# A change to a kernel

A Trainium2 kernel in raw Bass. Each change is traced through the code before it is run; then its result is given, and at the end why.

## The inputs

From the reference program:

~~~python
kernel_name = 'mk_prb_d2_jaxref_r4_8b3d3a'
~~~

The reference program's inputs, by name, type and shape:

~~~text
L0_attn_x: float32 [8, 1024, 256]
L0_attn_Wq: float32 [256, 256]
L0_attn_Wk: float32 [256, 256]
L0_attn_Wv: float32 [256, 256]
L0_attn_Wo: float32 [256, 256]
L0_ffn_W_gate: float32 [256, 8]
L0_ffn_b_gate: float32 [8]
L0_ffn_W1: float32 [8, 256, 256]
L0_ffn_b1: float32 [8, 256]
L0_ffn_W2: float32 [8, 256, 256]
L0_ffn_b2: float32 [8, 256]
L1_attn_Wq: float32 [256, 256]
L1_attn_Wk: float32 [256, 256]
L1_attn_Wv: float32 [256, 256]
L1_attn_Wo: float32 [256, 256]
L1_attn_bo: float32 [256]
L1_ffn_We: float32 [8, 256, 256]
L1_ffn_be: float32 [8, 256]
L1_ffn_Wg: float32 [256, 8]
L1_ffn_bg: float32 [8]
~~~

## The kernel

This version passes the check below. Parts that the changes do not touch are left out, as marked.

~~~python
from contextlib import ExitStack
import concourse.bass as bass
from concourse import mybir
F32 = mybir.dt.float32
BF16 = mybir.dt.bfloat16
ALU = mybir.AluOpType
ACT = mybir.ActivationFunctionType
AX_X = mybir.AxisListType.X
P = 128
BANK = 512
NB, T, D = 8, 1024, 256
H, DH = 16, 16
E = 8
GR = 16
EPS = 1e-5
TINY = 1e-12
LOWEST = -3.0e38
LAYERS = 2
NT = T // P
KD = D // P
GH = 4
NG = H // GH
HS = 32
VW = DH + 1
VROW = H * VW + HS - VW
CH = T // BANK
STACK = 6 * DH
Q_PARTS = (0, 0, 0, 1, 1, 2)
K_PARTS = (0, 1, 2, 0, 1, 0)
MROWS = 2
SROWS = STACK + MROWS
HT = NT // CH
NSETS = CH * NG
UNITS = [(n, k) for n in range(NSETS) for k in range((n // NG + 1) * HT)]
NU = len(UNITS)
FIRST = [next(u for u in range(NU) if UNITS[u][0] == n) for n in range(NSETS)]
LAST = [max(u for u in range(NU) if UNITS[u][0] == n) for n in range(NSETS)]
DRAIN = 4
def pieces_of(n):
    c = n % NSETS // NG
    return [(j, t, a, min(a + BANK, (t + 1) * P)) for a in range(0, (c + 1) * BANK, BANK)
            for j in range(GH) for t in range(c * HT, (c + 1) * HT)]
NPIECES = ([4] * 8 + [0] * 2 + [6, 6, 6, 7, 7] + [5] * 6 + [2] + [5] * 4 + [4] * 3 + [4] * 8 + [0]
           + [4] * 4 + [0] + [4] * 4 + [0])
STREAM = [(n, k) for n in range(2, NSETS + 2) for k in range(len(pieces_of(n)))]
assert len(NPIECES) == NU and sum(NPIECES) == len(STREAM)
TURNS = {}
for n in range(2, NSETS + 2):
    end = 1 + sum(1 for m, _ in STREAM if m <= n)
    TURNS[next(s for s in range(NU) if sum(NPIECES[:s + 1]) >= end - 1) + 1] = n
QUANTA = CH * E * KD
LAG = 3
NHALVES = 2 * QUANTA + LAG
CHUNK_HALVES = QUANTA + LAG
X_FULL = 25
def spread(first, last, count, light):
    n = [1 if s in light else 0 for s in range(first, last + 1)]
    rest, free = count - sum(n), [k for k, a in enumerate(n) if a == 0]
    for m, k in enumerate(free):
        n[k] = (m + 1) * rest // len(free) - m * rest // len(free)
    return n
HALVES = ([0] * 3 + spread(3, X_FULL, CHUNK_HALVES, (3, 4, 5, 6, 7, 8, 9))
          + spread(X_FULL + 1, NU - 1, NHALVES - CHUNK_HALVES, (30, 31, 32, 33, 45)))
assert len(HALVES) == NU and sum(HALVES) == NHALVES and max(HALVES) <= 2
OT0, Y0 = LAST[NG - 1] + 3, X_FULL + 2
LN0, XT0, PROJ0, V0 = Y0 + 1, Y0 + 2, (30, 31, 32, 33), (45, 45, 46, 47)
GATES, GATE_ROWS = (0, 12), (1, 13)
LN1, XT1, PROJ1, V1 = 4, 5, (6, 6, 7, 7), (8, 9, 10, 11)
OT1, Y1 = LAST[NSETS - 1] + 3, LAST[NSETS - 1] + 4
WB_FIRST = (3, 18)
NP = 2 * KD
def now(l, s):
    return [(0, NU + s), (1, s)] if l == 1 and s < DRAIN else [(l, s)]
def unit(l, s):
    return s if l >= 0 and 0 <= s < NU else None
def bundle(l, s):
    if not 0 <= s < NU:
        return []
    a = sum(NPIECES[:s])
    return [(n, k) for n, k in STREAM[a:a + NPIECES[s]] if l >= 0 or n >= NSETS]
def turned(l, s):
    n = TURNS.get(s)
    return n if n is not None and (l >= 0 or n >= NSETS) else None
def halves(l, s):
    a = sum(HALVES[:s])
    return list(range(a, a + HALVES[s])) if l >= 0 and 0 <= s < NU else []
def begun(l, s):
    return [p // 2 for p in halves(l, s) if p % 2 == 1 and p < 2 * QUANTA]
def experts_done(l, s):
    for p in halves(l, s):
        if (p - LAG + 1) % QUANTA == 0 and p >= LAG:
            return (p - LAG) // QUANTA
    return None
def ends_set(s):
    return LAST.index(s) if s in LAST else None
def projections(l, s):
    return ([(1, n, l) for n, at_step in enumerate(PROJ1) if at_step == s and l >= 0]
            + [(0, n, l + 1) for n, at_step in enumerate(PROJ0) if at_step == s])
# ... lines 99 to 106 left out
def is_diag(u):
    n, k = UNITS[u]
    return k >= n // NG * HT
DIAG_NO = {u: n for n, u in enumerate(u for u in range(NU) if is_diag(u))}
NDIAG = len(DIAG_NO)
BEFORE = [(-1, s) for s in range(LN0, NU)]
BODY = [(l, s) for l in range(LAYERS) for s in range(NU + (DRAIN if l == LAYERS - 1 else 0))]
def uses():
    mx, st, begin = {}, {}, {}
    for part in (BEFORE, BODY):
        for l, s in part:
            if s == 0:
                begin[l] = (len(mx), len(st))
            for n, k in bundle(l, s):
                mx[l, "max", n, k] = len(mx)
            if unit(l, s) is not None:
                for j in range(GH):
                    st[l, "unit", s, j] = len(st)
            for r, d in now(l, s):
                if turned(r, d) is not None:
                    mx[r, "turn", turned(r, d)] = len(mx)
                if r >= 0 and ends_set(d - 2) is not None:
                    mx[r, "out", ends_set(d - 2)] = len(mx)
                for c, at_step in enumerate((OT0, OT1)):
# ... lines 131 to 148 left out
MX, ST, BEGIN = uses()
LOOP_MX, LOOP_ST = BEGIN[0]
NMX, NST = len(MX) - LOOP_MX, len(ST) - LOOP_ST
assert LOOP_MX % 2 == LOOP_ST % 2 == NMX % 2 == NST % 2 == 0
NY = 2 * CH
def attention_moe_kernel(nc, A, out):
    ctx = ExitStack()
    with ctx:
        def sb(name, shape, dt=F32):
            return ctx.enter_context(nc.sbuf_tensor(name, shape, dt))
        def sem(name):
            return ctx.enter_context(nc.semaphore(name))
# ... lines 161 to 164 left out
        bg = [sb(f"bg{l}", [P, E]) for l in range(LAYERS)]
# ... lines 166 to 172 left out
        parts = sb("parts", [P, KD, 2, 3, BANK], BF16)
        rest = sb("rest", [P, 2, BANK])
# ... lines 175 to 201 left out
        mT = sb("mT", [MROWS * GH * HT, P], BF16)
        graw = sb("graw", [P, NT, E])
        gs = sb("gs", [P, NT, E])
        gtot = sb("gtot", [P, NT])
        ginv = sb("ginv", [P, NT])
        rank = graw
        gate = sb("gate", [P, NT, GR])
        cgt = sb("cgt", [P, HT, E, E])
        cge = sb("cge", [P, HT, E, E])
        earlier = sb("earlier", [P, E, E])
        qk_dram = nc.dram_tensor("qk_parts", (CH, KD, 2, 3, P, BANK), BF16, kind="Internal").ap()
        gate_dram = nc.dram_tensor("gate_rows", (CH, E, BANK), F32, kind="Internal").ap()
        def bank(name):
            return ctx.enter_context(nc.psum_tensor(name, [P, BANK], F32))
# ... lines 216 to 219 left out
        py = [bank(f"py{n}") for n in range(2)]
        w_attn = [sem(f"w_attn{l}") for l in range(LAYERS)]
# ... lines 222 to 227 left out
        mx_full = sem("mx_full")
        mx_read = sem("mx_read")
        st_full = sem("st_full")
        st_read = sem("st_read")
        parts_ready = sem("parts_ready")
# ... lines 233 to 236 left out
        logits_ready = sem("logits_ready")
        gexp_ready = sem("gexp_ready")
        gate_ready = sem("gate_ready")
# ... lines 240 to 242 left out
        mrow_loaded = sem("mrow_loaded")
# ... lines 244 to 249 left out
        hs_used = sem("hs_used")
        y_read = sem("y_read")
        hi_ready = sem("hi_ready")
        mid_ready = sem("mid_ready")
# ... lines 254 to 258 left out
        def at(i, l, per_round, n):
            return i * (LAYERS * per_round) + (l * per_round + n)
        def apart(eng):
            eng.sem_inc(waits_passed, 1)
        def mx_no(i, *key):
            return i * NMX + MX[key]
        def st_no(i, *key):
            return i * NST + ST[key]
        def mx_done(i, *key):
            return mx_no(i, *key) + 3
        def st_done(i, *key):
            return st_no(i, *key) + 3
        def own_chain(eng, s, per_iter):
            count, before = [0], [0]
            def link(i, ins):
                count[0] += 1
                ins.then_inc(s, 1)
                eng.wait_ge(s, i * per_iter + (before[0] + count[0]))
                apart(eng)
            def enter_loop():
                before[0], count[0] = count[0], 0
            def leave_loop():
                assert count[0] == per_iter, (count, per_iter)
# ... lines 282 to 284 left out
            def load(dst, src, s):
                sp.dma_start(dst, src).then_inc(s, 16)
# ... lines 287 to 394 left out
        def _(pool):
# ... lines 396 to 418 left out
            pool.memset(mrest[:], 0.0).then_inc(consts, 1)
            def deviations(i, l, c):
                ts = slice(c * HT, (c + 1) * HT)
                pool.wait_ge(stat_ready, at(i, l, CH, c + 1))
                apart(pool)
                link(i, pool.tensor_scalar(rstd[:, ts], mv[:, ts, 1], EPS, None, ALU.add))
                pool.tensor_tensor(rstd[:, ts], rstd[:, ts], half[:, 0:HT], ALU.pow).then_inc(rstd_ready, 1)
            def split_maxima(i, l, n):
                pool.wait_ge(mx_read, mx_done(i, l, "max", n, len(pieces_of(n)) - 1))
                apart(pool)
                m = GH * HT
                link(i, pool.tensor_scalar(mrest[:], rmax[:, n % 2], -1.0, None, ALU.mult))
                link(i, pool.tensor_copy(mparts[:, 0:m], mrest[:]))
                link(i, pool.tensor_tensor(mrest[:], mrest[:], mparts[:, 0:m], ALU.subtract))
                pool.tensor_copy(mparts[:, m:2 * m], mrest[:]).then_inc(msplit_ready, 1)
            def spread_gates(i, l, n):
                c = n // E
                if n % E == 0:
                    pool.wait_ge(gate_stored[c], at(i, l, 16, 16))
                    apart(pool)
                last = 2 * (n - 4) + 2 if n >= 4 else 0
                pool.wait_ge(hs_ready, at(i, l, QUANTA, 2 + last))
                apart(pool)
                pool.dma_start(wb[:, n % 4], gate_dram[c, n % E].partition_broadcast(P)
                               ).then_inc(wb_loaded[n % 4], 16)
            def gate_rows(i, l, q):
                c, e, k = q // (E * KD), q // KD % E, q % KD
                n = c * E + e
                pool.wait_ge(wb_loaded[n % 4], at(i, l, 64, 16 * (n // 4 + 1)))
                pool.wait_ge(hs_used, at(i, l, QUANTA, q + 1))
                if l == 0:
                    pool.wait_ge(h_read, i * QUANTA + (q + 2))
                    src = hid[:, q % 2]
                else:
                    src = xnT[:, k, c * BANK:(c + 1) * BANK]
                pool.tensor_tensor(hs[:, (l * QUANTA + q) % 3], src, wb[:, n % 4], ALU.mult).then_inc(hs_ready, 1)
            spread_at = {}
            for l in range(LAYERS):
                for n in range(CH * E):
                    free = 0
                    if n >= 4:
                        free = next(s for s in range(NU) if 2 * (n - 4) + 1 in begun(l, s))
                    spread_at.setdefault((l, max(free, WB_FIRST[n // E])), []).append(n)
            def step(i, l, s):
                for r, d in now(l, s):
                    if turned(r, d) is not None:
                        split_maxima(i, r, turned(r, d))
                for q in begun(l, s):
                    gate_rows(i, l, q)
                for c, n, r in projections(l, s - 1):
                    pool.wait_ge(mid_ready, at(i, r, CH * NP, c * NP + n + 1))
                    pool.tensor_tensor(parts[:, n // 2, n % 2, 2], rest[:, n % 2], parts[:, n // 2, n % 2, 1],
                                       ALU.subtract).then_inc(parts_ready, 1)
                if unit(l, s) is not None and is_diag(s):
                    pool.wait_ge(st_read, st_done(i, l, "unit", s, GH - 1))
                    apart(pool)
                    tri = probs[:, s % 2, :, 0:P]
                    pool.affine_select(out=tri, in_=tri, compare_op=ALU.is_ge, fill=0.0, base=0,
                                       pattern=[[0, GH], [1, P]], channel_multiplier=-1).then_inc(masked, 1)
                if s == LN1 and l >= 0:
                    deviations(i, l, 1)
                if s == LN0:
                    deviations(i, l + 1, 0)
                for n in spread_at.get((l, s), []):
                    spread_gates(i, l, n)
            for l, s in BEFORE:
# ... lines 485 to 491 left out
        def _(act):
            act.wait_ge(consts, 1)
            for col, (s, n) in enumerate(((st_read, 2), (h_read, 1), (o_read, 1))):
                act.activation(graw[:, 0, col:col + 1], half[:, 0:1], ACT.Exp).then_inc(s, n)
            load = lambda dst, src, s: act.dma_start(dst, src).then_inc(s, 16)
            for dst, src in ((w1, A["w1"]), (w2, A["w2"])):
                load(dst[:], src.rearrange("e (k p) n -> p e k n", p=P), w_moe[0])
# ... lines 499 to 505 left out
            load(we[:], A["we"].rearrange("e (k p) n -> p e k n", p=P), w_moe[1])
            def full(i, *key):
                act.wait_ge(st_full, st_no(i, *key) + 1)
                return pst[ST[key] % 2]
            def exponentials(i, l, s, j):
                w = unit_cols(s)[1]
                if j == 0:
                    act.wait_ge(probs_used, at(i, l, NU, s + 1))
                ps = full(i, l, "unit", s, j)
                act.activation(probs[:, s % 2, j, 0:w], ps[:, 0:w], ACT.Exp, scale=DH ** -0.5).then_inc(st_read, 1)
            def hidden(i, l, p):
                if l == 0 and p % 2 == 1 and p < 2 * QUANTA:
                    q = p // 2
                    act.wait_ge(h_full, i * QUANTA + (q + 1))
                    act.wait_ge(hs_ready, at(i, 0, QUANTA, q + 1))
                    act.wait_ge(w_moe[0], 48)
                    act.activation(hid[:, q % 2], ph[:], ACT.Relu,
                                   bias=b1[:, q // KD % E, q % KD:q % KD + 1]).then_inc(h_read, 1)
            def step(i, l, s):
                ps = halves(l, s)
                if unit(l, s) is not None:
                    exponentials(i, l, s, 0)
                for p in ps[:1]:
                    hidden(i, l, p)
                if unit(l, s) is not None:
                    exponentials(i, l, s, 1)
                for p in ps[1:]:
                    hidden(i, l, p)
                for r, d in now(l, s):
                    n = ends_set(d - 1)
                    if r >= 0 and n is not None:
                        act.wait_ge(probs_used, at(i, r, NU, 2 + d))
                        act.activation(oraw[:], po[:], ACT.Copy).then_inc(o_read, 1)
                if l == 1 and s in GATES:
                    c = GATES.index(s)
                    act.wait_ge(logits_ready, i * CH + (c + 1))
                    act.activation(graw[:, c * HT:(c + 1) * HT], gs[:, c * HT:(c + 1) * HT],
                                   ACT.Exp).then_inc(gexp_ready, 1)
                for c, n, r in projections(l, s - 1):
                    act.wait_ge(mx_read, mx_done(i, l, "proj", c, n))
                    act.activation(parts[:, n // 2, n % 2, 1], rest[:, n % 2], ACT.Copy).then_inc(mid_ready, 1)
                if unit(l, s) is not None:
                    exponentials(i, l, s, 2)
                    exponentials(i, l, s, 3)
                for r, d in now(l, s):
                    for c, at_step in enumerate((OT0, OT1)):
                        if r >= 0 and d == at_step:
                            if (r, c) in ((0, 0), (1, 1)):
                                act.wait_ge(stored[1 - c], i * 16 + (1 + 16 * c))
                            for k in range(KD):
                                ps = full(i, r, "oT", c, k)
                                act.activation(attn[:, k], ps[:], ACT.Copy).then_inc(st_read, 1)
                    for c, at_step in enumerate((XT0, XT1)):
                        if d == at_step and (r >= 0 or c == 0):
                            for k in range(KD):
                                ps = full(i, r, "xT", c, k)
                                act.activation(xnT[:, k, c * BANK:(c + 1) * BANK], ps[:],
                                               ACT.Copy).then_inc(st_read, 1)
                    for c, n, r1 in projections(r, d):
                        if (r, c) != (-1, 0):
                            act.wait_ge(qk_stored[n // 2], at(i, r1, CH * 32, c * 32))
                        act.wait_ge(mx_full, mx_no(i, r, "proj", c, n) + 1)
                        act.activation(parts[:, n // 2, n % 2, 0], pmx[MX[r, "proj", c, n] % 2][:],
                                       ACT.Copy).then_inc(hi_ready, 1)
                    for t, _ in value_tiles(r, d):
                        ps = full(i, r, "v", t)
                        dst = v[:, t, 0:H * VW].rearrange("p (h d) -> p h d", d=VW)[:, :, 0:DH]
                        act.activation(dst, ps[:, 0:D].rearrange("p (h d) -> p h d", d=DH), ACT.Copy)
                        act.activation(graw[:, t], ps[:, D:D + E], ACT.Copy).then_inc(st_read, 1)
            for l, s in BEFORE:
                step(0, l, s)
# ... lines 577 to 580 left out
        def _(dve):
# ... lines 582 to 584 left out
            link, enter_loop, leave_loop = own_chain(dve, dve_done, LAYERS * (CH + 5 * CH + 2 * NSETS) + 7 * CH)
            def full(i, *key):
                dve.wait_ge(mx_full, mx_no(i, *key) + 1)
                return pmx[MX[key] % 2]
            def statistics(i, c):
                for t in range(c * HT, (c + 1) * HT):
                    ins = dve.bn_stats(stats[:, t], x[:, t])
                link(i, ins)
                for t in range(c * HT, (c + 1) * HT):
                    ins = dve.bn_aggr(mv[:, t], stats[:, t])
                ins.then_inc(stat_ready, 1)
            def normalise(i, l, c):
                dve.wait_ge(rstd_ready, at(i, l, CH, c + 1))
                for t in range(c * HT, (c + 1) * HT):
                    dve.tensor_scalar(xn[:, t - c * HT], x[:, t], mv[:, t, 0:1], rstd[:, t:t + 1], ALU.subtract,
                                      ALU.mult).then_inc(xn_ready, 1)
            def maximum(i, l, n, k):
                j, t, a, b = pieces_of(n)[k]
                col = j * HT + t % HT
                if k == 0 and (l, n) not in ((-1, NSETS), (-1, NSETS + 1)):
                    dve.wait_ge(msplit_ready, at(i, l, NSETS, n - 1))
                    apart(dve)
                src = full(i, l, "max", n, k)[:, 0:b - a]
                if b < (t + 1) * P:
                    dve.tensor_reduce(rmax0[:, col:col + 1], src, AX_X, ALU.max).then_inc(mx_read, 1)
                else:
                    apart(dve)
                    if a:
                        dve.wait_ge(mx_read, mx_done(i, l, "max", n, k - GH * HT))
                        apart(dve)
                    dve.tensor_tensor_reduce(
                        out=src, in0=src, in1=mask[:, BANK - (b - a):BANK], op0=ALU.add,
                        op1=ALU.max, scale=1.0, scalar=rmax0[:, col:col + 1] if a else LOWEST,
                        accum_out=rmax[:, n % 2, col:col + 1]).then_inc(mx_read, 1)
            def begin_gates(i, l, c):
                ts = slice(c * HT, (c + 1) * HT)
                if c == 0:
                    dve.wait_ge(st_read, i * NST + (BEGIN[l][1] + 2))
                else:
                    dve.wait_ge(st_read, st_done(i, l, "v", NT - 1))
                dve.wait_ge(w_attn[l], 96)
                link(i, dve.tensor_tensor(gs[:, ts], graw[:, ts], bg[l][:].unsqueeze(1).broadcast_to([P, HT, E]),
                                          ALU.add))
                if l == 1:
                    link(i, dve.tensor_reduce(gtot[:, ts], gs[:, ts], AX_X, ALU.max))
                    dve.tensor_tensor(gs[:, ts], gs[:, ts], gtot[:, ts].unsqueeze(2).broadcast_to([P, HT, E]),
                                      ALU.subtract).then_inc(logits_ready, 1)
            def end_gates(i, l, c):
                ts = slice(c * HT, (c + 1) * HT)
                tile_e = lambda a: a[:, ts].unsqueeze(2).broadcast_to([P, HT, E])
                value, picked = gs[:, ts], gate[:, ts, 0:E]
                if l == 1:
                    dve.wait_ge(gexp_ready, i * CH + (c + 1))
                    link(i, dve.tensor_reduce(gtot[:, ts], graw[:, ts], AX_X, ALU.add))
                    link(i, dve.reciprocal(ginv[:, ts], gtot[:, ts]))
                    link(i, dve.tensor_tensor(value, graw[:, ts], tile_e(ginv), ALU.mult))
                other = value.unsqueeze(2).broadcast_to([P, HT, E, E])
                own = value.unsqueeze(3).broadcast_to([P, HT, E, E])
                dve.tensor_tensor(cgt[:], other, own, ALU.is_gt)
                link(i, dve.tensor_tensor(cge[:], other, own, ALU.is_ge))
                link(i, dve.tensor_tensor(cge[:], cge[:], earlier[:].unsqueeze(1).broadcast_to([P, HT, E, E]),
                                          ALU.mult))
                link(i, dve.tensor_tensor(cgt[:], cgt[:], cge[:], ALU.max))
                link(i, dve.tensor_reduce(rank[:, ts], cgt[:], AX_X, ALU.add))
                pick = dve.scalar_tensor_tensor(out=picked, in0=rank[:, ts], scalar=1.5, in1=value,
                                                op0=ALU.is_lt, op1=ALU.mult)
                if l == 1:
                    link(i, pick)
                    link(i, dve.tensor_reduce(gtot[:, ts], picked, AX_X, ALU.add))
                    link(i, dve.reciprocal(ginv[:, ts], gtot[:, ts]))
                    pick = dve.tensor_tensor(picked, picked, tile_e(ginv), ALU.mult)
                pick.then_inc(gate_ready, 1)
            def attention_output(i, l, n):
                g, c = n % NG, n // NG
                if n == NG:
                    dve.wait_ge(st_full, st_no(i, l, "oT", 0, KD - 1) + 1)
                src = full(i, l, "out", n)[:].rearrange("p (t h d) -> p t h d", h=GH, d=HS)
                total = osum[:, n % 2]
                link(i, dve.tensor_scalar(total, src[:, :, :, DH], TINY, None, ALU.max))
                link(i, dve.reciprocal(total, total))
                dst = otok[:, :, g * GH * DH:(g + 1) * GH * DH]
                dve.tensor_tensor(dst.rearrange("p t (h d) -> p t h d", d=DH), src[:, :, :, 0:DH],
                                  total.unsqueeze(3).broadcast_to([P, HT, GH, DH]),
                                  ALU.mult).then_inc(mx_read, 1)
            def add_attention(i, l, c):
                if l == LAYERS - 1:
                    dve.wait_ge(mx_full, mx_no(i, l, "y", 2 * c + 1) + 1)
                for b in range(2 * c, 2 * c + 2):
                    ps = full(i, l, "y", b)
                    rows = slice(2 * b, 2 * b + 2)
                    dst = x[:, rows] if l == 0 else result[:, 2 * b - c * HT:2 * b - c * HT + 2]
                    dve.tensor_tensor(dst.rearrange("p t d -> p (t d)"), ps[:],
                                      x[:, rows].rearrange("p t d -> p (t d)"), ALU.add).then_inc(mx_read, 1)
            def add_experts(i, l, c):
                dve.wait_ge(hs_used, at(i, l, QUANTA, 3 + (c + 1) * E * KD))
                for b in range(2):
                    t = c * HT + b * 2
                    dve.tensor_tensor(x[:, t:t + 2].rearrange("p t d -> p (t d)"), py[b][:],
                                      x[:, t:t + 2].rearrange("p t d -> p (t d)"), ALU.add).then_inc(y_read, 1)
            def step(i, l, s):
                if s == XT0:
                    normalise(i, l + 1, 0)
                if s == XT1 and l >= 0:
                    normalise(i, l, 1)
                if l >= 0 and s in GATES:
                    begin_gates(i, l, GATES.index(s))
                for n, k in bundle(l, s):
                    maximum(i, l, n, k)
                if experts_done(l, s) is not None:
                    add_experts(i, l, experts_done(l, s))
                for r, d in now(l, s):
                    n = turned(r, d)
                    if n is not None:
                        ps = full(i, r, "turn", n)
                        if (r, n) != (-1, NSETS):
                            dve.wait_ge(mrow_loaded, at(i, r, NSETS * 32, 32 * n))
                        dve.tensor_copy(mT[:], ps[:].bitcast(BF16)[0:MROWS * GH * HT, 0:P]).then_inc(mx_read, 1)
                    if r >= 0 and ends_set(d - 2) is not None:
                        attention_output(i, r, ends_set(d - 2))
                    for c, at_step in enumerate((Y0, Y1)):
                        if r >= 0 and d == at_step:
                            add_attention(i, r, c)
                    if r >= 0 and d in GATE_ROWS:
                        c = GATE_ROWS.index(d)
                        ps = full(i, r, "gateT", c)
                        dve.tensor_copy(gateT[0:GR, c * BANK:(c + 1) * BANK], ps[0:GR, :]).then_inc(mx_read, 1)
                    for c, n, r1 in projections(r, d):
                        p = c * NP + n
                        dve.wait_ge(hi_ready, at(i, r1, CH * NP, p + 1))
                        dve.wait_ge(parts_ready, at(i, r1, CH * NP, p + 1))
                        dve.tensor_tensor(rest[:, n % 2], pmx[MX[r, "proj", c, n] % 2][:],
                                          parts[:, n // 2, n % 2, 0], ALU.subtract).then_inc(mx_read, 1)
                if s == LN0:
                    if l == 0:
                        dve.wait_ge(mx_read, mx_done(i, l, "y", 1))
                    else:
                        dve.wait_ge(x_loaded[0], i * 16 + (16 if l < 0 else 32))
                    apart(dve)
                    statistics(i, 0)
                if s == LN1 and l >= 0:
                    if l == 0:
                        dve.wait_ge(x_loaded[1], i * 16 + 16)
                    else:
                        dve.wait_ge(mx_read, mx_done(i, 0, "y", 3))
                    apart(dve)
                    statistics(i, 1)
                if l >= 0 and s in GATES:
                    end_gates(i, l, GATES.index(s))
            for l, s in BEFORE:
                step(0, l, s)
            enter_loop()
# ... lines 736 to 740 left out
        def _(pe):
            pe.wait_ge(consts, 1)
            for b, (s, n) in enumerate(((probs_used, 2), (hs_used, 3))):
                pe.transpose(py[b][:, 0:P], ident[:], ident[:]).then_inc(s, n)
            def mx(i, *key):
                pe.wait_ge(mx_read, mx_no(i, *key) + 1)
                return pmx[MX[key] % 2]
            def st(i, *key):
                pe.wait_ge(st_read, st_no(i, *key) + 1)
                return pst[ST[key] % 2]
            def scores(i, l, s, j):
                if unit(l, s) is None:
                    return
                n, k = UNITS[s]
                a, w = unit_cols(s)
                a %= BANK
                if j == 0 and k == 0:
                    pe.wait_ge(mrow_loaded, at(i, l, NSETS * 32, 32 * (n + 1)))
                ps = st(i, l, "unit", s, j)
                keys = k_first[:, n % NG] if k < HT else k_second[:, n % 2]
                pe.matmul(ps[:, 0:w], keys[0:SROWS, j, k % HT * P:(k % HT + 1) * P],
                          qs[0:SROWS, n % NG, j, a:a + w], start=True, stop=True).then_inc(st_full, 1)
            def maxima(i, l, s, m):
                ps = bundle(l, s)
                if m >= len(ps):
                    return
                n, k = ps[m]
                j, t, a, b = pieces_of(n)[k]
                if k == 0:
                    pe.wait_ge(q_loaded[n % NG], at(i, l, 2 * 96, (n // NG + 1) * 96))
                    if n % NSETS < NG:
                        pe.wait_ge(k_first_loaded[n % NG], at(i, l, 96, (n // NSETS + 1) * 96))
                if k == GH * HT:
                    pe.wait_ge(k_second_loaded[n % 2], at(i, l, 2 * 96, (n % NG // 2 + 1) * 96))
                bk = mx(i, l, "max", n, k)
                keys = k_first[:, n % NG] if a == 0 else k_second[:, n % 2]
                pe.matmul(bk[:, 0:b - a], qs[0:STACK, n % NG, j, t % HT * P:(t % HT + 1) * P],
                          keys[0:STACK, j, 0:b - a], start=True, stop=True).then_inc(mx_full, 1)
            def hidden(i, l, p):
                if l == 0 and p < 2 * QUANTA:
                    q, k = p // 2, p % 2
                    c, e, m = q // (E * KD), q // KD % E, q % KD
                    if k == 0:
                        pe.wait_ge(w_moe[0], 48)
                        pe.wait_ge(h_read, i * QUANTA + (q + 1))
                    mm = pe.matmul(ph[:], w1[:, e, k, m * P:(m + 1) * P],
                                   xnT[:, k, c * BANK:(c + 1) * BANK], start=(k == 0), stop=(k == KD - 1))
                    if k == KD - 1:
                        mm.then_inc(h_full, 1)
            def expert_out(i, l, p, m):
                if p < LAG:
                    return
                q, t = (p - LAG) // 2, (p - LAG) % 2 * 2 + m
                e, k = q // KD % E, q % KD
                c = q // (E * KD)
                first, last = q % (E * KD) == 0, q % (E * KD) == E * KD - 1
                if t == 0:
                    pe.wait_ge(w_moe[l], 48 if l == 0 else 16)
                    pe.wait_ge(hs_ready, at(i, l, QUANTA, 2 + q + 1))
                if first and t % 2 == 0:
                    pe.wait_ge(y_read, at(i, l, NY, 2 * c + t // 2 + 1))
                mm = pe.matmul(py[t // 2][:, t % 2 * D:(t % 2 + 1) * D],
                               hs[:, (l * QUANTA + q) % 3, t * P:(t + 1) * P], (w2 if l == 0 else we)[:, e, k],
                               start=first and t % 2 == 0, stop=last, skip_group_check=True)
                if t == HT - 1:
                    mm.then_inc(hs_used, 1)
# ... lines 807 to 829 left out
            def turn_maxima(i, l, n):
                pe.wait_ge(msplit_ready, at(i, l, NSETS, n + 1))
                bk = mx(i, l, "turn", n)
                apart(pe)
                pe.transpose(bk[:].bitcast(BF16)[0:MROWS * GH * HT, 0:P], mparts[:], identb[:]).then_inc(mx_full, 1)
            def turn_set(i, l, n):
                pe.wait_ge(o_read, at(i, l, NSETS, 1 + n + 1))
                bk = mx(i, l, "out", n)
                for t in range(HT):
                    mm = pe.transpose(bk[:, t * P:(t + 1) * P], oraw[:, t * P:(t + 1) * P], ident[:])
                mm.then_inc(mx_full, 1)
            def turn_output(i, l, c):
                pe.wait_ge(mx_read, mx_done(i, l, "out", (c + 1) * NG - 1))
                for k in range(KD):
                    turn(i, st(i, l, "oT", c, k), otok, k)
            def project_output(i, l, c):
                pe.wait_ge(st_read, st_done(i, l, "oT", c, KD - 1))
                for b in range(2 * c, 2 * c + 2):
                    ps = mx(i, l, "y", b)
# ... lines 849 to 857 left out
            def turn_gates(i, l, c):
                pe.wait_ge(gate_ready, at(i, l, CH, c + 1))
                ps = mx(i, l, "gateT", c)
                for t in range(HT):
                    mm = pe.transpose(ps[0:GR, t * P:(t + 1) * P], gate[:, HT * c + t], ident[:])
                mm.then_inc(mx_full, 1)
            def project(i, l, c, n, r):
                pe.wait_ge(w_attn[r % LAYERS], 96)
                pe.wait_ge(st_read, st_done(i, l, "xT", c, KD - 1))
                ps = mx(i, l, "proj", c, n)
                tile, q = n // 2, n % 2
# ... lines 869 to 878 left out
            def step(i, l, s):
                one, two = halves(l, s)[:1], halves(l, s)[1:]
                maxima(i, l, s, 0)
                for p in one:
                    hidden(i, l, p)
                maxima(i, l, s, 1)
                scores(i, l, s, 0)
                for p in two:
                    hidden(i, l, p)
                maxima(i, l, s, 2)
                attend(i, l, s)
                maxima(i, l, s, 3)
                scores(i, l, s, 1)
                for p in one:
                    expert_out(i, l, p, 0)
                maxima(i, l, s, 4)
                scores(i, l, s, 2)
                for p in one:
                    expert_out(i, l, p, 1)
                maxima(i, l, s, 5)
                for p in two:
                    expert_out(i, l, p, 0)
                scores(i, l, s, 3)
                for p in two:
                    expert_out(i, l, p, 1)
                maxima(i, l, s, 6)
                for r, d in now(l, s):
                    if turned(r, d) is not None:
                        turn_maxima(i, r, turned(r, d))
                    if r >= 0 and ends_set(d - 2) is not None:
                        turn_set(i, r, ends_set(d - 2))
                    for c, at_step in enumerate((OT0, OT1)):
                        if r >= 0 and d == at_step:
                            turn_output(i, r, c)
                    for c, at_step in enumerate((Y0, Y1)):
                        if r >= 0 and d == at_step:
                            project_output(i, r, c)
                    if r >= 0 and d in GATE_ROWS:
                        turn_gates(i, r, GATE_ROWS.index(d))
                    for c, at_step in enumerate((XT0, XT1)):
                        if d == at_step and (r >= 0 or c == 0):
                            pe.wait_ge(xn_ready, at(i, r + 1 - c, NT, (c + 1) * HT))
                            for k in range(KD):
                                turn(i, st(i, r, "xT", c, k), xn, k)
                    for c, n, r1 in projections(r, d):
                        project(i, r, c, n, r1)
                    for t, r1 in value_tiles(r, d):
                        values(i, r, t, r1)
# ... lines 927 to 931 left out
def kernel(**inputs):
# ... lines 933 to 955 left out
    def declare(name, a):
        a = np.ascontiguousarray(a)
        arrays[f"in_{name}"] = a
        return nc.dram_tensor(f"in_{name}", a.shape, mybir.dt.from_np(a.dtype), kind="ExternalInput").ap()
# ... lines 960 to 963 left out
    out = nc.dram_tensor("out_0", (NB, T, D), F32, kind="ExternalOutput").ap()
# ... lines 965 to 968 left out
~~~

## The check

Each version is built for the chip and then run in the instruction-level simulator with its race detector on. The run must end, and the outputs must be finite and agree with the reference within bounds. A version can fail by a data race, a semaphore race, a deadlock, NaN or inf, wrong values, a read of memory that it has not written, or a refusal by the build. The simulator fills memory that was never written with NaN and refuses most reads of bytes that still belong to an earlier tile.

## Change 1, to the kernel above

~~~diff
--- before.py
+++ after.py
@@ -44,6 +44,7 @@
            + [4] * 4 + [0] + [4] * 4 + [0])
 STREAM = [(n, k) for n in range(2, NSETS + 2) for k in range(len(pieces_of(n)))]
 assert len(NPIECES) == NU and sum(NPIECES) == len(STREAM)
+BEFORE_TURN = 3
 TURNS = {}
 for n in range(2, NSETS + 2):
     end = 1 + sum(1 for m, _ in STREAM if m <= n)
@@ -60,11 +61,12 @@
         n[k] = (m + 1) * rest // len(free) - m * rest // len(free)
     return n
 HALVES = ([0] * 3 + spread(3, X_FULL, CHUNK_HALVES, (3, 4, 5, 6, 7, 8, 9))
-          + spread(X_FULL + 1, NU - 1, NHALVES - CHUNK_HALVES, (30, 31, 32, 33, 45)))
-assert len(HALVES) == NU and sum(HALVES) == NHALVES and max(HALVES) <= 2
+          + spread(X_FULL + 1, NU + 2, NHALVES - CHUNK_HALVES, (30, 31, 32, 33, 45)))
+assert len(HALVES) == NU + 3 and sum(HALVES) == NHALVES and max(HALVES) <= 2
 OT0, Y0 = LAST[NG - 1] + 3, X_FULL + 2
 LN0, XT0, PROJ0, V0 = Y0 + 1, Y0 + 2, (30, 31, 32, 33), (45, 45, 46, 47)
-GATES, GATE_ROWS = (0, 12), (1, 13)
+GATES, GATE_ROWS = (0, 12), (2, 14)
+GATE_PARTS, GATE_PACE = 13, 2
 LN1, XT1, PROJ1, V1 = 4, 5, (6, 6, 7, 7), (8, 9, 10, 11)
 OT1, Y1 = LAST[NSETS - 1] + 3, LAST[NSETS - 1] + 4
 WB_FIRST = (3, 18)
@@ -82,15 +84,12 @@
     n = TURNS.get(s)
     return n if n is not None and (l >= 0 or n >= NSETS) else None
 def halves(l, s):
-    a = sum(HALVES[:s])
-    return list(range(a, a + HALVES[s])) if l >= 0 and 0 <= s < NU else []
+    return [(r, sum(HALVES[:d]) + m) for r, d in now(l, s) if r >= 0 and 0 <= d < len(HALVES)
+            for m in range(HALVES[d])]
 def begun(l, s):
-    return [p // 2 for p in halves(l, s) if p % 2 == 1 and p < 2 * QUANTA]
+    return [(r, p // 2) for r, p in halves(l, s) if p % 2 == 1 and p < 2 * QUANTA]
 def experts_done(l, s):
-    for p in halves(l, s):
-        if (p - LAG + 1) % QUANTA == 0 and p >= LAG:
-            return (p - LAG) // QUANTA
-    return None
+    return [(r, (p - LAG) // QUANTA) for r, p in halves(l, s) if p >= LAG and (p - LAG + 1) % QUANTA == 0]
 def ends_set(s):
     return LAST.index(s) if s in LAST else None
 def projections(l, s):
@@ -117,14 +116,16 @@
         for l, s in part:
             if s == 0:
                 begin[l] = (len(mx), len(st))
-            for n, k in bundle(l, s):
+            for n, k in bundle(l, s)[:BEFORE_TURN]:
+                mx[l, "max", n, k] = len(mx)
+            if turned(l, s) is not None:
+                mx[l, "turn", turned(l, s)] = len(mx)
+            for n, k in bundle(l, s)[BEFORE_TURN:]:
                 mx[l, "max", n, k] = len(mx)
             if unit(l, s) is not None:
                 for j in range(GH):
                     st[l, "unit", s, j] = len(st)
             for r, d in now(l, s):
-                if turned(r, d) is not None:
-                    mx[r, "turn", turned(r, d)] = len(mx)
                 if r >= 0 and ends_set(d - 2) is not None:
                     mx[r, "out", ends_set(d - 2)] = len(mx)
                 for c, at_step in enumerate((OT0, OT1)):
@@ -457,28 +458,27 @@
                 for n in range(CH * E):
                     free = 0
                     if n >= 4:
-                        free = next(s for s in range(NU) if 2 * (n - 4) + 1 in begun(l, s))
+                        free = next(s for s in range(NU) if (l, 2 * (n - 4) + 1) in begun(l, s))
                     spread_at.setdefault((l, max(free, WB_FIRST[n // E])), []).append(n)
             def step(i, l, s):
-                for r, d in now(l, s):
-                    if turned(r, d) is not None:
-                        split_maxima(i, r, turned(r, d))
-                for q in begun(l, s):
-                    gate_rows(i, l, q)
-                for c, n, r in projections(l, s - 1):
-                    pool.wait_ge(mid_ready, at(i, r, CH * NP, c * NP + n + 1))
-                    pool.tensor_tensor(parts[:, n // 2, n % 2, 2], rest[:, n % 2], parts[:, n // 2, n % 2, 1],
-                                       ALU.subtract).then_inc(parts_ready, 1)
+                if turned(l, s) is not None:
+                    split_maxima(i, l, turned(l, s))
+                if s == XT1 and l >= 0:
+                    deviations(i, l, 1)
+                if s == XT0:
+                    deviations(i, l + 1, 0)
+                for r, q in begun(l, s):
+                    gate_rows(i, r, q)
                 if unit(l, s) is not None and is_diag(s):
                     pool.wait_ge(st_read, st_done(i, l, "unit", s, GH - 1))
                     apart(pool)
                     tri = probs[:, s % 2, :, 0:P]
                     pool.affine_select(out=tri, in_=tri, compare_op=ALU.is_ge, fill=0.0, base=0,
                                        pattern=[[0, GH], [1, P]], channel_multiplier=-1).then_inc(masked, 1)
-                if s == LN1 and l >= 0:
-                    deviations(i, l, 1)
-                if s == LN0:
-                    deviations(i, l + 1, 0)
+                for c, n, r in projections(l, s - 1):
+                    pool.wait_ge(mid_ready, at(i, r, CH * NP, c * NP + n + 1))
+                    pool.tensor_tensor(parts[:, n // 2, n % 2, 2], rest[:, n % 2], parts[:, n // 2, n % 2, 1],
+                                       ALU.subtract).then_inc(parts_ready, 1)
                 for n in spread_at.get((l, s), []):
                     spread_gates(i, l, n)
             for l, s in BEFORE:
@@ -522,31 +522,32 @@
                     act.activation(hid[:, q % 2], ph[:], ACT.Relu,
                                    bias=b1[:, q // KD % E, q % KD:q % KD + 1]).then_inc(h_read, 1)
             def step(i, l, s):
-                ps = halves(l, s)
+                work = halves(l, s)
+                for r, p in work[:1]:
+                    hidden(i, r, p)
                 if unit(l, s) is not None:
                     exponentials(i, l, s, 0)
-                for p in ps[:1]:
-                    hidden(i, l, p)
-                if unit(l, s) is not None:
-                    exponentials(i, l, s, 1)
-                for p in ps[1:]:
-                    hidden(i, l, p)
+                if l == 1 and s in GATES:
+                    c = GATES.index(s)
+                    act.wait_ge(logits_ready, i * CH + (c + 1))
+                    act.activation(graw[:, c * HT:(c + 1) * HT], gs[:, c * HT:(c + 1) * HT],
+                                   ACT.Exp).then_inc(gexp_ready, 1)
                 for r, d in now(l, s):
                     n = ends_set(d - 1)
                     if r >= 0 and n is not None:
                         act.wait_ge(probs_used, at(i, r, NU, 2 + d))
                         act.activation(oraw[:], po[:], ACT.Copy).then_inc(o_read, 1)
-                if l == 1 and s in GATES:
-                    c = GATES.index(s)
-                    act.wait_ge(logits_ready, i * CH + (c + 1))
-                    act.activation(graw[:, c * HT:(c + 1) * HT], gs[:, c * HT:(c + 1) * HT],
-                                   ACT.Exp).then_inc(gexp_ready, 1)
+                if unit(l, s) is not None:
+                    exponentials(i, l, s, 1)
+                for r, p in work[1:]:
+                    hidden(i, r, p)
+                if unit(l, s) is not None:
+                    exponentials(i, l, s, 2)
+                if unit(l, s) is not None:
+                    exponentials(i, l, s, 3)
                 for c, n, r in projections(l, s - 1):
                     act.wait_ge(mx_read, mx_done(i, l, "proj", c, n))
                     act.activation(parts[:, n // 2, n % 2, 1], rest[:, n % 2], ACT.Copy).then_inc(mid_ready, 1)
-                if unit(l, s) is not None:
-                    exponentials(i, l, s, 2)
-                    exponentials(i, l, s, 3)
                 for r, d in now(l, s):
                     for c, at_step in enumerate((OT0, OT1)):
                         if r >= 0 and d == at_step:
@@ -616,44 +617,53 @@
                         out=src, in0=src, in1=mask[:, BANK - (b - a):BANK], op0=ALU.add,
                         op1=ALU.max, scale=1.0, scalar=rmax0[:, col:col + 1] if a else LOWEST,
                         accum_out=rmax[:, n % 2, col:col + 1]).then_inc(mx_read, 1)
-            def begin_gates(i, l, c):
-                ts = slice(c * HT, (c + 1) * HT)
-                if c == 0:
-                    dve.wait_ge(st_read, i * NST + (BEGIN[l][1] + 2))
-                else:
-                    dve.wait_ge(st_read, st_done(i, l, "v", NT - 1))
-                dve.wait_ge(w_attn[l], 96)
-                link(i, dve.tensor_tensor(gs[:, ts], graw[:, ts], bg[l][:].unsqueeze(1).broadcast_to([P, HT, E]),
-                                          ALU.add))
-                if l == 1:
-                    link(i, dve.tensor_reduce(gtot[:, ts], gs[:, ts], AX_X, ALU.max))
-                    dve.tensor_tensor(gs[:, ts], gs[:, ts], gtot[:, ts].unsqueeze(2).broadcast_to([P, HT, E]),
-                                      ALU.subtract).then_inc(logits_ready, 1)
-            def end_gates(i, l, c):
+            def gates(i, l, c, part):
                 ts = slice(c * HT, (c + 1) * HT)
                 tile_e = lambda a: a[:, ts].unsqueeze(2).broadcast_to([P, HT, E])
                 value, picked = gs[:, ts], gate[:, ts, 0:E]
-                if l == 1:
+                other = value.unsqueeze(2).broadcast_to([P, HT, E, E])
+                own = value.unsqueeze(3).broadcast_to([P, HT, E, E])
+                if part == 0:
+                    if c == 0:
+                        dve.wait_ge(st_read, i * NST + (BEGIN[l][1] + 2))
+                    else:
+                        dve.wait_ge(st_read, st_done(i, l, "v", NT - 1))
+                    dve.wait_ge(w_attn[l], 96)
+                    link(i, dve.tensor_tensor(value, graw[:, ts], bg[l][:].unsqueeze(1).broadcast_to([P, HT, E]),
+                                              ALU.add))
+                elif part == 1 and l == 1:
+                    link(i, dve.tensor_reduce(gtot[:, ts], value, AX_X, ALU.max))
+                elif part == 2 and l == 1:
+                    dve.tensor_tensor(value, value, tile_e(gtot), ALU.subtract).then_inc(logits_ready, 1)
+                elif part == 3 and l == 1:
                     dve.wait_ge(gexp_ready, i * CH + (c + 1))
                     link(i, dve.tensor_reduce(gtot[:, ts], graw[:, ts], AX_X, ALU.add))
+                elif part == 4 and l == 1:
                     link(i, dve.reciprocal(ginv[:, ts], gtot[:, ts]))
+                elif part == 5 and l == 1:
                     link(i, dve.tensor_tensor(value, graw[:, ts], tile_e(ginv), ALU.mult))
-                other = value.unsqueeze(2).broadcast_to([P, HT, E, E])
-                own = value.unsqueeze(3).broadcast_to([P, HT, E, E])
-                dve.tensor_tensor(cgt[:], other, own, ALU.is_gt)
-                link(i, dve.tensor_tensor(cge[:], other, own, ALU.is_ge))
-                link(i, dve.tensor_tensor(cge[:], cge[:], earlier[:].unsqueeze(1).broadcast_to([P, HT, E, E]),
-                                          ALU.mult))
-                link(i, dve.tensor_tensor(cgt[:], cgt[:], cge[:], ALU.max))
-                link(i, dve.tensor_reduce(rank[:, ts], cgt[:], AX_X, ALU.add))
-                pick = dve.scalar_tensor_tensor(out=picked, in0=rank[:, ts], scalar=1.5, in1=value,
-                                                op0=ALU.is_lt, op1=ALU.mult)
-                if l == 1:
-                    link(i, pick)
-                    link(i, dve.tensor_reduce(gtot[:, ts], picked, AX_X, ALU.add))
+                elif part == 6:
+                    dve.tensor_tensor(cgt[:], other, own, ALU.is_gt)
+                elif part == 7:
+                    link(i, dve.tensor_tensor(cge[:], other, own, ALU.is_ge))
+                elif part == 8:
+                    link(i, dve.tensor_tensor(cge[:], cge[:], earlier[:].unsqueeze(1).broadcast_to([P, HT, E, E]),
+                                              ALU.mult))
+                elif part == 9:
+                    link(i, dve.tensor_tensor(cgt[:], cgt[:], cge[:], ALU.max))
+                elif part == 10:
+                    link(i, dve.tensor_reduce(rank[:, ts], cgt[:], AX_X, ALU.add))
+                elif part == 11:
+                    pick = dve.scalar_tensor_tensor(out=picked, in0=rank[:, ts], scalar=1.5, in1=value,
+                                                    op0=ALU.is_lt, op1=ALU.mult)
+                    if l == 1:
+                        link(i, pick)
+                        link(i, dve.tensor_reduce(gtot[:, ts], picked, AX_X, ALU.add))
+                    else:
+                        pick.then_inc(gate_ready, 1)
+                elif part == 12 and l == 1:
                     link(i, dve.reciprocal(ginv[:, ts], gtot[:, ts]))
-                    pick = dve.tensor_tensor(picked, picked, tile_e(ginv), ALU.mult)
-                pick.then_inc(gate_ready, 1)
+                    dve.tensor_tensor(picked, picked, tile_e(ginv), ALU.mult).then_inc(gate_ready, 1)
             def attention_output(i, l, n):
                 g, c = n % NG, n // NG
                 if n == NG:
@@ -667,6 +677,7 @@
                                   total.unsqueeze(3).broadcast_to([P, HT, GH, DH]),
                                   ALU.mult).then_inc(mx_read, 1)
             def add_attention(i, l, c):
+                dve.wait_ge(y_read, at(i, l, NY, 2 + 2 * (c + 1)))
                 if l == LAYERS - 1:
                     dve.wait_ge(mx_full, mx_no(i, l, "y", 2 * c + 1) + 1)
                 for b in range(2 * c, 2 * c + 2):
@@ -681,24 +692,30 @@
                     t = c * HT + b * 2
                     dve.tensor_tensor(x[:, t:t + 2].rearrange("p t d -> p (t d)"), py[b][:],
                                       x[:, t:t + 2].rearrange("p t d -> p (t d)"), ALU.add).then_inc(y_read, 1)
+            def turn_maxima(i, l, n):
+                ps = full(i, l, "turn", n)
+                if (l, n) != (-1, NSETS):
+                    dve.wait_ge(mrow_loaded, at(i, l, NSETS * 32, 32 * n))
+                dve.tensor_copy(mT[:], ps[:].bitcast(BF16)[0:MROWS * GH * HT, 0:P]).then_inc(mx_read, 1)
             def step(i, l, s):
-                if s == XT0:
-                    normalise(i, l + 1, 0)
-                if s == XT1 and l >= 0:
-                    normalise(i, l, 1)
-                if l >= 0 and s in GATES:
-                    begin_gates(i, l, GATES.index(s))
-                for n, k in bundle(l, s):
-                    maximum(i, l, n, k)
-                if experts_done(l, s) is not None:
-                    add_experts(i, l, experts_done(l, s))
+                work = bundle(l, s)
+                for m in range(max(len(work), 2 * BEFORE_TURN - 2)):
+                    if m == BEFORE_TURN and turned(l, s) is not None:
+                        turn_maxima(i, l, turned(l, s))
+                    for n, k in work[m:m + 1]:
+                        maximum(i, l, n, k)
+                    if m == 1 and s == XT0:
+                        normalise(i, l + 1, 0)
+                    if m == 1 and s == XT1 and l >= 0:
+                        normalise(i, l, 1)
+                    for c, first in enumerate(GATES):
+                        part = ((s - first) * 4 + m) * GATE_PACE
+                        if l >= 0 and s >= first and m < 4:
+                            for n in range(part, min(part + GATE_PACE, GATE_PARTS)):
+                                gates(i, l, c, n)
+                for r, c in experts_done(l, s):
+                    add_experts(i, r, c)
                 for r, d in now(l, s):
-                    n = turned(r, d)
-                    if n is not None:
-                        ps = full(i, r, "turn", n)
-                        if (r, n) != (-1, NSETS):
-                            dve.wait_ge(mrow_loaded, at(i, r, NSETS * 32, 32 * n))
-                        dve.tensor_copy(mT[:], ps[:].bitcast(BF16)[0:MROWS * GH * HT, 0:P]).then_inc(mx_read, 1)
                     if r >= 0 and ends_set(d - 2) is not None:
                         attention_output(i, r, ends_set(d - 2))
                     for c, at_step in enumerate((Y0, Y1)):
@@ -728,8 +745,6 @@
                         dve.wait_ge(mx_read, mx_done(i, 0, "y", 3))
                     apart(dve)
                     statistics(i, 1)
-                if l >= 0 and s in GATES:
-                    end_gates(i, l, GATES.index(s))
             for l, s in BEFORE:
                 step(0, l, s)
             enter_loop()
@@ -879,32 +894,38 @@
             def step(i, l, s):
                 one, two = halves(l, s)[:1], halves(l, s)[1:]
                 maxima(i, l, s, 0)
-                for p in one:
-                    hidden(i, l, p)
+                for r, p in one:
+                    hidden(i, r, p)
+                    if r == 1:
+                        expert_out(i, r, p, 0)
                 maxima(i, l, s, 1)
                 scores(i, l, s, 0)
-                for p in two:
-                    hidden(i, l, p)
                 maxima(i, l, s, 2)
                 attend(i, l, s)
+                if turned(l, s) is not None:
+                    turn_maxima(i, l, turned(l, s))
                 maxima(i, l, s, 3)
                 scores(i, l, s, 1)
-                for p in one:
-                    expert_out(i, l, p, 0)
+                for r, p in two:
+                    hidden(i, r, p)
+                    if r == 1:
+                        expert_out(i, r, p, 0)
                 maxima(i, l, s, 4)
+                for r, p in one:
+                    if r == 0:
+                        expert_out(i, r, p, 0)
                 scores(i, l, s, 2)
-                for p in one:
-                    expert_out(i, l, p, 1)
+                for r, p in one:
+                    expert_out(i, r, p, 1)
                 maxima(i, l, s, 5)
-                for p in two:
-                    expert_out(i, l, p, 0)
+                for r, p in two:
+                    if r == 0:
+                        expert_out(i, r, p, 0)
                 scores(i, l, s, 3)
-                for p in two:
-                    expert_out(i, l, p, 1)
+                for r, p in two:
+                    expert_out(i, r, p, 1)
                 maxima(i, l, s, 6)
                 for r, d in now(l, s):
-                    if turned(r, d) is not None:
-                        turn_maxima(i, r, turned(r, d))
                     if r >= 0 and ends_set(d - 2) is not None:
                         turn_set(i, r, ends_set(d - 2))
                     for c, at_step in enumerate((OT0, OT1)):
~~~

### Trace

1. Hunks in order.
   - `BEFORE_TURN = 3`.
   - `HALVES` grows to NU+3 entries; `GATE_ROWS` becomes (2, 14); `GATE_PARTS, GATE_PACE = 13, 2`.
   - `halves`, `begun` and `experts_done` go through `now` and return (layer, number) pairs.
   - `uses()`: the `turn` number moves after a step's first three maxima (pmx banks, `mx_full`, `mx_read`).
   - Pool: `spread_at`, `deviations` moved to XT1/XT0 (`rstd`), third parts moved after `affine_select`.
   - ACT: first `hidden` before exponentials 0; gate Exp and `oraw` copy moved earlier; second parts moved later.
   - DVE: gates cut into 13 parts (`gs`, `graw`, `gtot`, `ginv`, `cgt`, `cge`, `gate`); `add_attention` waits on `y_read`; `turn_maxima` and `normalise` sit among the maxima; `end_gates` call removed.
   - PE: `hidden`, `expert_out` and `turn_maxima` reordered (ph, py, pmx).

2. Does the table build? NU = 4·4+4·8 = 48, QUANTA = 32, NHALVES = 67, CHUNK_HALVES = 35. Lengths: 3+23+25 = 51 = NU+3. The first spread places 28 halves over 16 free steps, the second 27 over 20, so no entry exceeds 2. Sum 35+32 = 67. The asserts hold.

3. Are the late halves issued? Layer 0's steps 48..50 appear as (0, NU+s) in layer 1's steps 0..2, where layer 1 has `[0] * 3`; a step therefore holds one layer's halves. Layer 1's run at s = 48..50, inside DRAIN = 4. `spread_at` needs at most quantum 23, half 47, the 13th half of the second spread, which falls before step 48, so `next` finds it.

4. Does pmx numbering match all sides? `uses()` gives maxima 0..2, turn, maxima 3 onward. PE runs maxima 0,1,2, `attend`, `turn_maxima`, maxima 3. DVE calls `turn_maxima` at m == 3 before `maximum`; `max(len(work), 2 * BEFORE_TURN - 2)` is at least 4, so m = 3 is reached with an empty bundle. The last turn is at step 47 (NPIECES ends 4, 0), so leaving `now` loses none. Counts, and so parity, are unchanged.

5. Can Pool rewrite `mparts` while PE still reads turn n-1? `split_maxima` waits on the last maximum of set n. That set has at least 16 pieces, so its last comes after turn n-1, which follows only three pieces of its step. `mx_read` then covers the copy of turn n-1. Closed.

6. Gates: step `first`, m = 0..3 does parts 0-1, 2-3, 4-5, 6-7; the next step does 8-9, 10-11, 12. `min(part + GATE_PACE, GATE_PARTS)` empties later ranges. Links: parts 0, 7, 8, 9, 10 give 5 per call; layer 1 adds 1, 3, 4, 5, two in 11 and one in 12, which is 7. That matches `LAYERS * (CH + 5 * CH + 2 * NSETS) + 7 * CH`. `gate_ready` rises in part 11 for layer 0 and part 12 for layer 1, and PE reads `gate` one step later under `pe.wait_ge(gate_ready, ...)`.

7. Is an unlinked result read too soon? Part 6 writes `cgt`, read in part 9. Parts 7 and 8 are linked in between, and the Trainium skill states that VectorE's queue is strict FIFO. Its warning about a same-engine read-after-write asks for a semaphore, and waiting on those later completions supplies one. Part 2's `value` reaches ACT through `logits_ready`; part 3 waits on `gexp_ready`. `rank` is `graw`, but V1 fills its tiles at steps 8-11 and V0 at 45-47, clear of steps 0-1 and 12-13.

8. Does the middle of DVE's step lock against ACT? In layer 1 step 12, DVE at m = 1 issues part 2, then part 3 waits for Exp. ACT needs only `hidden` and exponentials 0 first. PE issues scores 0 after maxima 1, which DVE has already consumed. The `oraw` copy, which waits for PE's attend after maxima 2, follows the Exp. At step 0 the first `hidden` is for layer 0, and PE issues its matmul before maxima 1. No cycle.

9. Pool cycles? `deviations` now precedes `gate_rows` in step XT1 or XT0; statistics ended the step before, so DVE's `normalise` wait at m = 1 is fed. Third parts wait on `mid_ready` after exponentials 3, and PE issues scores 3 before its projections. At step 7, n = 2 needs `parts_ready` for n = 0, projected at step 6 and finished in step 7 without DVE's tail. Closed.

10. Early layer 1 `expert_out`: with two halves PE runs one m0, two m0, one m1, two m1. Could t = 0 of q+1 before t = 3 of q wait for ever? Its `hs_ready` comes from half p-2, in an earlier step. Pool's q+1 needs `hs_used` only through q-2, the start value being 3.

11. The dangerous boundary is p = 34 with p = 35: t = 0 of chunk 1 would wait `y_read` 3, `add_experts` waits `hs_used` 19, and that needs t = 3 of q = 15. If both fell in one step, PE would block. The first spread ends exactly with half 34 at step 25; half 35 is in step 26. DVE adds at the end of step 25. Closed by `CHUNK_HALVES = QUANTA + LAG`.

12. py accumulation: order 0,2,1,3 keeps t = 0 before t = 1 in py[0] and t = 2 before t = 3 in py[1]. `start` clears one bank only. The Trainium skill says matmuls complete in program order, so `hs_used` on t = 3 covers the other reads of that quantum.

13. Late addition to x: layer 0 chunk 1 is added in layer 1's step 2, attention in step 3, statistics in step 4. `add_attention` waits `y_read` 2+2(c+1): 4 and 6 from the starting 2, both produced by DVE itself earlier (steps 25 and 50, before 27 and 51). The write of x is complete before it is read.

14. Late readers: `wb[0]` for layer 1 loads at step 3 after `hs_ready` at(i,1,32,2) = 34, that is 2+32, all of layer 0. xnT's second half is rewritten at step 5, after PE's transposes, which follow layer 0's last `hidden`. Wait values for `hid`, ph and hs stay monotone per layer.

15. The SP steps, `attend`, `project`, `store_gates` and the rest of `uses` are left out; the printed changes move no semaphore total they could need. The riskiest access is the tail of experts against attention on x, closed by `dve.wait_ge(y_read, at(i, l, NY, 2 + 2 * (c + 1)))`; next is step 11, closed by the aligned spread. No fault was found, so the forecast is a pass.

Verdict before the run: it passes the check (chance of passing: 83 in 100).

### Result

The version passed the check.

## Why change 1 passed

A near version failed with a data race:

~~~text
RaceCondition: Single-core race (core 0)
READ(x) without proper synchronization with prior op WRITE(x) which is DVE instruction #913, but this READ is only synchronized with DVE instructions through #912.
Prior Instruction I-7653 : DVE TensorTensor wait:S[hs_used]>=R[DVE_tmp_7650] out=[dt.float32@x_set+1024:[[2048, 128], [1, 512]]] in=[dt.float32@py0_set:[[512, 128], [1, 512]], dt.float32@x_set+1024:[[2048, 128], [1, 512]]] op=AluOpType.add  update:S[y_read]++1
[cut]
~~~

From that version to this one:

~~~diff
--- before.py
+++ after.py
@@ -678,4 +678,5 @@
                                   ALU.mult).then_inc(mx_read, 1)
             def add_attention(i, l, c):
+                dve.wait_ge(y_read, at(i, l, NY, 2 + 2 * (c + 1)))
                 if l == LAYERS - 1:
                     dve.wait_ge(mx_full, mx_no(i, l, "y", 2 * c + 1) + 1)
~~~

The likeliest break is the expert tail against the attention sum on `x`. `HALVES` now runs to step 50, so `add_experts` for chunk 1 writes `x` there, and `add_attention` reads the same rows at `Y1` = 51.

In the kernel before change 1 the halves ended at step 47. `attention_output` for set 7 followed at step 49, and its linked instructions made DVE wait for a later DVE completion. The move puts the write after that link. Chunk 0 still has such a link: `attention_output` for set 4 comes after `add_experts` in step 25.

`dve.wait_ge(y_read, at(i, l, NY, 2 + 2 * (c + 1)))` closes the gap, waiting for 4 and 6 in the first round and layer.

The near version lacks only that line. Its message names the write at `x_set+1024` from `py0_set`: 4 tiles of 256, so chunk 1, b = 0. The read was synchronised only through #912, one short of #913. The reader is cut; it is likely the `x` operand in `add_attention`, and the layer is not named.

The rule comes from the message and the Trainium skill: DVE program order does not make a same-engine read-after-write safe. Not run on a chip.

The trace in hindsight. The forecast was right. Step 13 decided it: it set the expert write at step 50 against the attention read at step 51 and named the `y_read` wait. Recounted, 2 + 2·1 = 4 and 2 + 2·2 = 6 hold.



Step 13 did not say what had covered the pair before: the links of `attention_output` at step 49, when the experts ended at 47. Its starting `y_read` of 2 is inferred from the wait values; the initial increments of `y_read` are not printed.

Step 4's unchanged counts rest partly on the left-out lines of `uses`, and step 15 names other unseen parts. The pass settles for the simulator the doubts about deadlock, py order and late readers.

To carry over. When a same-engine write is moved to a later step, find which wait (here a linked instruction's) stood between it and its reader, and check that one covering the write still does, or that another wait that covers it, such as one on the write's own semaphore, or an explicit drain replaces it.
